# A change to a kernel

A Trainium2 kernel in raw Bass. Each change is traced through the code before it is run; then its result is given, and at the end why.

## The inputs

From the reference program:

~~~python
kernel_name = 'mk_gnn_preln_d4_gnn_r16_dd00a3'
~~~

The reference program's inputs, by name, type and shape:

~~~text
x: float32 [3125, 160]
src: int32 [100000]
dst: int32 [100000]
edge_attr_16: float32 [100000, 16]
edge_attr_3: float32 [100000, 3]
edge_attr_4: float32 [100000, 4]
edge_attr_64: float32 [100000, 64]
edge_attr_8: float32 [100000, 8]
node_vec1: float32 [3125, 1]
L0_gnn_W_skip0: float32 [64, 96]
L0_gnn_W_skip1: float32 [32, 32]
L0_gnn_W_nl0: float32 [64, 64]
L0_gnn_W_nl1: float32 [32, 32]
L0_gnn_W_fc1: float32 [64, 64]
L0_gnn_W_fc2: float32 [64, 224]
L0_gnn_W_out_s: float32 [96, 96]
L0_gnn_W_out_v: float32 [128, 32]
L1_gnn_W_sc_s: float32 [64, 64]
L1_gnn_W_sc_v: float32 [32, 32]
L1_gnn_W1_s: float32 [64, 64]
L1_gnn_W1_v: float32 [32, 32]
L1_gnn_W2_s: float32 [96, 64]
L1_gnn_W2_v: float32 [96, 32]
L1_gnn_W3: float32 [96, 1]
L1_gnn_fcW1: float32 [8, 64]
L1_gnn_fcW2: float32 [64, 192]
L2_gnn_Wfc1: float32 [16, 64]
L2_gnn_Wfc2: float32 [64, 192]
L2_gnn_Wsc0: float32 [64, 64]
L2_gnn_Wsc1: float32 [32, 32]
L2_gnn_Wl1_0: float32 [64, 64]
L2_gnn_Wl1_1: float32 [32, 32]
L2_gnn_Wl2_s: float32 [96, 64]
L2_gnn_Wl2_v: float32 [96, 32]
L2_gnn_Wa: float32 [96, 1]
L3_gnn_gamma_s: float32 [64]
L3_gnn_beta_s: float32 [64]
L3_gnn_gamma_v: float32 [32]
L3_gnn_Ws_src: float32 [64, 64]
L3_gnn_Wv_src: float32 [32, 32]
L3_gnn_Ws_dst: float32 [64, 64]
L3_gnn_Wv_dst: float32 [32, 32]
L3_gnn_W_rbf: float32 [16, 224]
L3_gnn_W_alpha: float32 [96, 64]
L3_gnn_alpha_dot: float32 [1, 4, 16]
L3_gnn_Ws_val: float32 [96, 64]
L3_gnn_Wv_val: float32 [128, 32]
L3_gnn_Wg: float32 [64, 32]
L3_gnn_w2_ss: float32 [64]
L3_gnn_w2_sv: float32 [64]
L3_gnn_w2_vs: float32 [32]
L3_gnn_w2_vv0: float32 [32]
L3_gnn_w2_vv1: float32 [32]
L3_gnn_Ws_vlin: float32 [96, 64]
L3_gnn_Wv_vlin: float32 [128, 32]
L3_gnn_Wps: float32 [64, 64]
L3_gnn_Wpv: float32 [32, 32]
~~~

## The kernel

This version passes the check below. Parts that the changes do not touch are left out, as marked.

~~~python
import itertools
import math
from contextlib import ExitStack
import concourse.bass as bass
from concourse import mybir
ALU = mybir.AluOpType
ACT = mybir.ActivationFunctionType
AX = mybir.AxisListType.X
F32 = mybir.dt.float32
I32 = mybir.dt.int32
I16 = mybir.dt.int16
P = 128
NODES, DIM = 3125, 160
SLOTS = 25
# ... lines 15 to 23 left out
HALF = 13
HALVES = ((0, HALF), (HALF, SLOTS))
# ... lines 26 to 29 left out
S, V = 64, 32
# ... lines 31 to 60 left out
def unrolled(count, stages):
    ahead, behind = min(lag for lag, _ in stages), max(lag for lag, _ in stages)
    for i in range(ahead, count + behind):
        for lag, stage in stages:
            if 0 <= i - lag < count:
                stage(i - lag)
def among_first(g, n):
    return isinstance(g, int) and g < n
def build(nc, a, out, layers=(0, 1, 2, 3)):
    with ExitStack() as ctx:
# ... lines 71 to 104 left out
        def carve():
            at = [0]
            def get(*dims, dt=F32):
                n = math.prod(dims)
# ... lines 109 to 112 left out
                v = v[:, 0:math.prod(dims)]
# ... lines 114 to 121 left out
        bank = ctx.enter_context(nc.psum_tensor("bank", [P, 8, 512], F32))
# ... lines 123 to 161 left out
        one = {n: sem(n) for n in (
            "blocks_zeroed", "weights_ready", "gate_weights_mm", "weights_whole",
            "keys_narrowed", "root_asked", "root_done", "table_in",
            "norm_ends", "normed", "h_ready", "h_turned", "h_in_sbuf", "h_mm", "h_out", "table_done", "sum_ready", "x_ready",
# ... lines 166 to 168 left out
            "scalars_in0", "scalars_in1", "hidden_mm", "hidden_out", "weights_mm", "rows_out", "messages_done",
            "sums_mm", "sums_added", "acc_zeroed", "acc_whole", "acc_turned", "acc_in_sbuf", "acc_mm", "acc_out",
# ... lines 171 to 187 left out
        def edge_views():
# ... lines 189 to 196 left out
            v.turned = g(2, GROUP, P)
# ... lines 198 to 222 left out
        def node_views():
# ... lines 224 to 228 left out
            v.small = g(8, SLOTS)
# ... lines 230 to 235 left out
        Nv = node_views()
        def l3_views():
# ... lines 238 to 252 left out
            v.turns = g(2, GROUP, 9)
# ... lines 254 to 326 left out
        def _(sp):
            n = 0
            def load(dst, src):
                nonlocal n
                sp.dma_start(dst, src).then_inc(loaded, 16)
# ... lines 332 to 334 left out
            load(src_i[:, 0:TILES], a["src"])
# ... lines 336 to 354 left out
            def table_out(l):
                tables = ((node_table[l], fore[:, 0:SLOTS * DIM].rearrange("p (j c) -> p j c", j=SLOTS)),) if l < 3 else \
                    ((src_table, fore[:, 0:SLOTS * DIM].rearrange("p (j c) -> p j c", j=SLOTS)), (dst_table, skip[:, :, 0:DIM]))
                for j0, j1 in HALVES:
                    sp.wait_ge(s.h_out, l * SLOTS + j1)
                    for table, rows in tables:
                        sp.dma_start(table.rearrange("(j p) c -> p j c", p=P)[:, j0:j1, :], rows[:, j0:j1, :]).then_inc(s.table_done, 16)
# ... lines 362 to 407 left out
            def sums_in(j):
                if j >= DEPTH:
                    sp.wait_ge(s.sum_ready, j - DEPTH + 1)
                for c in range(CHAINS):
                    sp.dma_start(Nv.car[:, j % DEPTH, c * 480:(c + 1) * 480],
                                 src_sum[c][j * P:(j + 1) * P, :]).then_inc(carried[j % DEPTH], 16)
            barrier(sp, "sp")
            unrolled(ALL_GROUPS, [(-2, edge_keys), (0, edge_scalars)])
            barrier(sp, "sp")
            unrolled(SLOTS, [(0, sums_in)])
            for l in (1, 2):
                table_out(l)
                barrier(sp, "sp")
                unrolled(ALL_GROUPS, [(0, scalars(l))])
                barrier(sp, "sp")
            if 3 in layers:
# ... lines 424 to 436 left out
                unrolled(GROUPS, [(0, rbf), (5, keep_h)])
# ... lines 438 to 459 left out
                unrolled(ALL_GROUPS, [(0, load_h)])
# ... lines 461 to 463 left out
            sp.dma_start(out[0:HALF * P].rearrange("(j p) c -> p j c", p=P), x[:, 0:HALF, :]).then_inc(moved, 16)
            sp.wait_ge(s.x_ready, 2)
            sp.dma_start(out[HALF * P:whole * P].rearrange("(j p) c -> p j c", p=P), x[:, HALF:whole, :]).then_inc(moved, 16)
# ... lines 467 to 470 left out
        def _(pool):
# ... lines 472 to 512 left out
            unrolled(ALL_GROUPS, [(0, scatter)])
            barrier(pool, "pool")
            for l in (1, 2):
# ... lines 516 to 518 left out
                unrolled(ALL_GROUPS, [(0, gathers_by_src(l))])
                barrier(pool, "pool")
            if 3 in layers:
# ... lines 522 to 532 left out
                unrolled(GROUPS, [(0, gather_both)])
# ... lines 534 to 546 left out
        def _(act):
            own = Steps()
            def wload(dst, src):
                act.dma_start(dst, src).then_inc(weights_in, 16)
# ... lines 551 to 601 left out
            asked = {"roots": 0, "functions": 0}
            def root(t, v):
                asked["roots"] += 1
                act.wait_ge(s.root_asked, asked["roots"])
                act.activation(t, v, ACT.Sqrt).then_inc(s.root_done, 1)
            def function(t, v, of, by=1.0):
                asked["functions"] += 1
                act.wait_ge(s.function_asked, asked["functions"])
                act.activation(t, v, of, scale=by).then_inc(s.function_done, 1)
            root(U.j, U.n2)
            barrier(act, "act")
            def roots(l, j0, j1):
                for row in (0,) if l < 3 else (0, 2, 4):
                    root(stats[:, 8, j0:j1], stats[:, row, j0:j1])
            def features(l):
                at = l * SLOTS
                def stage(j):
                    b = j % 4
                    act.wait_ge(s.normed, 2 * l + (1 if j < HALF else 2))
                    if j >= 4:
                        act.wait_ge(s.h_turned, at + j - 3)
                    if l < 3:
                        act.activation(Nv.h[:, b, 0:S], x[:, j, 0:S], ACT.Relu, bias=stats[:, 1, j:j + 1], scale=stats[:, 0, j:j + 1])
                        act.activation(Nv.h[:, b, S:DIM].rearrange("p (i m) -> p m i", i=3),
                                       x[:, j, S:DIM].rearrange("p (m i) -> p m i", i=3), ACT.Relu,
                                       bias=stats[:, 1, j:j + 1], scale=stats[:, 0, j:j + 1]).then_inc(s.h_ready, 1)
                    else:
                        act.activation(Nv.h[:, b, :], fore[:, j * DIM:(j + 1) * DIM], ACT.Copy).then_inc(s.h_ready, 1)
                return stage
            def features_turned(l):
                at = l * SLOTS
                def stage(j):
                    turn, _, buffer, deep = prep_places(l, j)
                    act.wait_ge(s.h_turned, at + j + 1)
                    if j >= deep:
                        act.wait_ge(s.h_mm, at + j - deep + 1)
                    scalars, vectors = bank[0:64, turn, 0:128], bank[0:96, turn, 128:256]
                    if l < 3:
                        act.activation(Nv.hT[0:64, buffer, 0, :], scalars, ACT.Copy)
                        act.activation(Nv.hT[0:96, buffer, 1, :], vectors, ACT.Copy).then_inc(s.h_in_sbuf, 1)
                    else:
                        act.activation(Nv.hT[0:64, buffer, 0, :], scalars, ACT.Identity, bias=beta_s[:], scale=gamma_s[:])
# ... lines 644 to 652 stand in the diff
                if g >= 2:
                    act.wait_ge(s.fc_mm, 2 * g - 2)
                act.activation(E.hid[0:64, b, :], bank[0:64, 0, :], ACT.Relu).then_inc(s.hid_out, 1)
            def fc_out(g):
                b = g % 2
                if g >= 2:
                    act.wait_ge(s.edges_done, g - 1)
                for i in range(2):
                    act.wait_ge(s.fc_mm, 2 * g + i + 1)
                    act.activation(E.w[:, b, 2 * i:2 * i + 2, :].rearrange("p t c -> p (t c)"), bank[:, 1, 0:448], ACT.Copy).then_inc(s.fc_out, 1)
            def run_out(g):
                b, f = g % 2, SPEC[0]["f"]
                for t in range(GROUP):
                    n = g * GROUP + t
                    if g >= 2:
                        act.wait_ge(put[t], (g - 1) * 16)
                    act.wait_ge(s.run_mm, n + 1)
                    act.activation(E.run[:, b, t * f:(t + 1) * f], bank[:, 6 + n % 2, 0:f], ACT.Copy).then_inc(s.run_out, 1)
            def hidden_out(l):
                at = (l - 1) * ALL_GROUPS
                def stage(g):
# ... lines 674 to 680 left out
            def rows_by_y0(l):
                at = (l - 1) * ALL_GROUPS
                def stage(g):
# ... lines 684 to 690 left out
                    last.then_inc(s.rows_out, 1)
                return stage
            def sums_turned(l):
                at = l * SLOTS
                vec, top = SPEC[l]["vec"], 64 if l == 3 else 96
                def stage(j):
                    turn, _, buffer, deep = post_places(l, j)
                    act.wait_ge(s.acc_turned, at + j + 1)
                    if j >= deep:
                        act.wait_ge(s.acc_mm, at + j - deep + 1)
                    act.activation(Nv.hT[0:top, buffer, 0, :], bank[0:top, turn, 0:128], ACT.Copy)
                    act.activation(Nv.hT[0:vec, buffer, 1:4, :], bank[0:vec, turn, 128:512].rearrange("p (i n) -> p i n", i=3),
                                   ACT.Copy).then_inc(s.acc_in_sbuf, 1)
                return stage
            def sums_out(l):
                conv = conv_view(l)
                def stage(j):
                    place = post_places(l, j)[1]
                    act.wait_ge(s.acc_mm, l * SLOTS + j + 1)
                    by = {1: attr, 2: rcnt}[l][:, j:j + 1] if l in (1, 2) else 1.0
                    act.activation(conv[:, j, :], bank[:, place, 0:OUT_WIDTH[l]], ACT.Copy, scale=by).then_inc(s.acc_out, 1)
                return stage
            def post_windows(l):
                unrolled(SLOTS, [(0, sums_turned(l)), (2, sums_out(l))])
            def after_first():
                turned, out = sums_turned(0), sums_out(0)
                ready, ready_turned = features(1), features_turned(1)
                for j in range(HALF):
                    turned(j)
                    out(j)
                function(skip[:, 0:HALF, 0:96], conv_view(0)[:, 0:HALF, 0:96], ACT.Sigmoid)
                roots(1, 0, HALF)
                ready(0)
                for i in range(SLOTS - HALF):
                    turned(HALF + i)
                    ready(i + 1)
                    ready_turned(i)
                    out(HALF + i)
                ready_turned(HALF - 1)
                function(skip[:, HALF:SLOTS, 0:96], conv_view(0)[:, HALF:SLOTS, 0:96], ACT.Sigmoid)
                roots(1, HALF, SLOTS)
                ready(HALF)
                for j in range(HALF, SLOTS):
                    if j + 1 < SLOTS:
# ... lines 735 to 746 stand in the diff
                act.wait_ge(put[t], ALL_GROUPS * 16)
            barrier(act, "act")
            after_first()
            for l in (1, 2):
                barrier(act, "act")
                unrolled(ALL_GROUPS, [(-1, rows_by_y0(l)), (-3, hidden_out(l))])
                barrier(act, "act")
                if l == 1:
                    after_second()
            if 3 in layers:
                post_windows(2)
                prep(3)
                barrier(act, "act")
                def m1_turned(h):
                    act.wait_ge(s.m1_turned, h + 1)
                    act.activation(T.t1[:, h % 2], bank[:, 1:3, 0:384], ACT.Copy).then_inc(s.m1_in_sbuf, 1)
                def weights_by_y0_3(h):
                    b, at = h // 2 % 2, h % 2 * 2
                    act.wait_ge(s.w3_mm, h + 1)
                    for t in range(2):
                        act.activation(T.w[:, b, at + t, 0:96], bank[:, 0, t * 256:t * 256 + 96], ACT.Copy,
# ... lines 768 to 792 left out
                unrolled(TILES // 2, [(-3, m1_turned), (1, linear_out), (-3, values_out), (0, m2_turned),
# ... lines 794 to 824 left out
                unrolled(ALL_GROUPS, [(-1, spread), (0, places)])
# ... lines 826 to 828 left out
                post_windows(3)
                barrier(act, "act")
        @block.tensor
        def _(pe):
# ... lines 833 to 836 left out
            def features_turns(l):
                def stage(j):
                    turn, _, _, deep = prep_places(l, j)
                    pe.wait_ge(s.h_ready, l * SLOTS + j + 1)
                    if j >= deep:
                        pe.wait_ge(s.h_in_sbuf, l * SLOTS + j - deep + 1)
                    for i, (c0, w) in enumerate([(0, 64), (64, 96)]):
                        last = nc.tensor.transpose(bank[0:w, turn, i * P:(i + 1) * P], Nv.h[:, j % 4, c0:c0 + w], ident[:])
                    last.then_inc(s.h_turned, 1)
                return stage
            def features_products(l):
                def stage(j):
                    _, place, buffer, deep = prep_places(l, j)
                    pe.wait_ge(s.h_in_sbuf, l * SLOTS + j + 1)
                    if j >= deep:
                        pe.wait_ge(s.h_out, l * SLOTS + j - deep + 1)
                    o = bank[:, place, :]
                    if l == 0:
                        to_s, to_v = o[:, 0:160], o[:, 160:352]
                    else:
                        both = o[:, 0:320].rearrange("p (a c) -> p a c", a=2)
                        to_s, to_v = both[:, :, 0:S], both[:, :, S:DIM]
                    nc.tensor.matmul(to_s, Nv.hT[0:64, buffer, 0, :], wt[f"in_s{l}"][:], start=True, stop=True)
                    nc.tensor.matmul(to_v, Nv.hT[0:96, buffer, 1, :], wt[f"in_v{l}"][:], start=True, stop=True).then_inc(s.h_mm, 1)
                return stage
            warmed = itertools.count(1)
            def products_on_x(count):
                for _ in range(count):
                    nc.tensor.matmul(bank[:, OUT_BANKS[3], 0:480], ident[:], x[:, 0:3, :].rearrange("p j c -> p (j c)"),
                                     start=True, stop=True)
            def warm():
# ... lines 868 to 875 stand in the diff
                if g:
                    pe.wait_ge(s.hid_out, g)
                nc.tensor.matmul(bank[0:64, 0, :], wt["fc1_0"][:], E.attr[0:64, b, :], start=True, stop=True).then_inc(s.hid_mm, 1)
            def edge_weights(i):
                def stage(g):
                    b = g % 2
                    pe.wait_ge(s.hid_out, g + 1)
                    if g or i:
                        pe.wait_ge(s.fc_out, 2 * g + i)
                    for t in range(2):
                        at = (2 * i + t) * P
                        last = nc.tensor.matmul(bank[:, 1, t * 224:(t + 1) * 224], E.hid[0:64, b, at:at + P], wt["fc2_0"][:],
                                                start=True, stop=True)
                    last.then_inc(s.fc_mm, 1)
                return stage
            table = fore[:, 0:SLOTS * DIM].rearrange("p (j c) -> p j c", c=DIM)
            held = [pe.alloc_register(f"pe_held{i}") for i in range(16)]
            def window_rows(u):
                if u >= UNITS:
                    return table[:, u - UNITS + 1, :]
                if u % 16 == 0:
# ... lines 897 to 900 left out
            def rows_by_dst(g):
# ... lines 902 to 905 left out
                for i in range(2):
                    rows = window_rows(2 * g + i)
                    for t in (2 * i, 2 * i + 1):
                        last = nc.tensor.matmul(rows_mm(b)[:, t, 0:DIM], E.turned[:, b, t, :], rows, start=True, stop=True)
# ... lines 910 to 957 left out
            def sums_turns(l):
                vec = SPEC[l]["vec"]
                top = 64 if l == 3 else 96
                def stage(j):
                    turn, _, _, deep = post_places(l, j)
                    if l == 0:
                        pe.wait_ge(s.sum_ready, j + 1)
                        rows = Nv.sum[:, j % 2, :]
# ... lines 966 to 974 left out
            def sums_products(l):
                vec, out_s = SPEC[l]["vec"], SPEC[l]["out_s"]
                top = 64 if l == 3 else 96
                def stage(j):
                    _, place, buffer, deep = post_places(l, j)
                    pe.wait_ge(s.acc_in_sbuf, l * SLOTS + j + 1)
                    if j >= deep:
                        pe.wait_ge(s.acc_out, l * SLOTS + j - deep + 1)
                    o = bank[:, place, :]
                    last = nc.tensor.matmul(o[:, 0:out_s], Nv.hT[0:top, buffer, 0, :], wt[f"out_s{l}"][:], start=True, stop=True)
                    for i in range(3):
                        last = nc.tensor.matmul(o[:, out_s + V * i:out_s + V * (i + 1)], Nv.hT[0:vec, buffer, 1 + i, :], wt[f"out_v{l}"][:],
                                                start=True, stop=True)
                    if l in (1, 2):
                        last = nc.tensor.matmul(o[:, 160:161], Nv.hT[0:96, buffer, 0, :], wt[f"out_a{l}"][:], start=True, stop=True)
                    last.then_inc(s.acc_mm, 1)
                return stage
            def post_windows(l):
                unrolled(SLOTS, [(0, sums_turns(l)), (2, sums_products(l))])
            def after_first():
                turns, products = sums_turns(0), sums_products(0)
                ready, ready_products = features_turns(1), features_products(1)
                for j in range(HALF):
                    turns(j)
                    products(j)
                for i in range(SLOTS - HALF):
                    turns(HALF + i)
                    ready(i)
                    products(HALF + i)
                    ready_products(i)
                ready(HALF - 1)
                ready_products(HALF - 1)
                pe.wait_ge(s.h_out, SLOTS + HALF)
                warm()
# ... lines 1009 to 1015 stand in the diff
            after_first()
            for l in (1, 2):
                barrier(pe, "pe")
                unrolled(ALL_GROUPS, [(0, sums_by_window(l)), (-2, weights_by_hidden(l)), (-3, hidden_by_scalars(l))])
                barrier(pe, "pe")
                post_windows(l)
                if l == 1:
                    prep(2)
            if 3 in layers:
                prep(3)
                barrier(pe, "pe")
                def edge_w3(h):
                    g, b, at = h // 2, h // 2 % 2, h % 2 * 2
                    if at == 0:
                        pe.wait_ge(s.rbf_in1 if b else s.rbf_in0, 16 * (g // 2 + 1))
                    if h:
                        pe.wait_ge(s.w3_out, h)
                    for t in range(2):
                        last = nc.tensor.matmul(bank[:, 0, t * 256:t * 256 + 224], T.rb[0:16, b, (at + t) * P:(at + t + 1) * P],
                                                wt["rbf"][:], start=True, stop=True)
                    last.then_inc(s.w3_mm, 1)
# ... lines 1037 to 1072 left out
                unrolled(TILES // 2, [(-3, turn_m1), (1, linear), (-3, values), (0, turn_m2), (-6, edge_w3)])
# ... lines 1074 to 1121 left out
                unrolled(ALL_GROUPS, [(0, attended)])
                barrier(pe, "pe")
                products_on_x(WARM)
                post_windows(3)
                barrier(pe, "pe")
        @block.vector
        def _(dve):
# ... lines 1129 to 1137 left out
            asked = {"roots": 0, "functions": 0}
# ... lines 1139 to 1143 left out
            def inverse_root(v, width, eps, t, r):
                V_.tensor_scalar(v, v, 1.0 / width, eps, ALU.mult, ALU.add).then_inc(dve_own, c.step())
                asked_of_act(s.root_asked, s.root_done, "roots")
# ... lines 1147 to 1248 left out
                    scale(f"{w}{l}", down)
                scale(f"out_a{l}", down * (0.1 if l == 1 else 1.0))
            scale("rbf", r3, 160, 192)
            scale("rbf", r2, 192, 224)
            for at, rows, col, by in ((64, 32, 0, r3), (96, 32, 1, r2), (32, 32, 2, r2), (96, 32, 2, r2)):
                V_.tensor_scalar(w2[at:at + rows, col:col + 1], w2[at:at + rows, col:col + 1], by, None, ALU.mult).then_inc(dve_own, c.step())
                dve.wait_ge(dve_own, c.n)
            tt(U.j[0:96, 0:64], wt["val_s"][:, 96:160], alpha_dot[0:96], ALU.mult).then_inc(dve_own, c.step())
            dve.wait_ge(dve_own, c.n)
            V_.tensor_reduce(wt["val_s"][:, 160:164], U.j[0:96, 0:64].rearrange("p (h c) -> p h c", h=4), AX, ALU.add).then_inc(dve_own, c.step())
            dve.wait_ge(dve_own, c.n)
            scale("val_s", 0.2, 160, 164)
            V_.tensor_scalar(alpha_dot[:], alpha_dot[:], 0.8, None, ALU.mult).then_inc(dve_own, c.step())
            dve.wait_ge(dve_own, c.n)
            V_.tensor_scalar(wt["lin_s"][:], wt["lin_s"][:], w2[0:96, 0:1], None, ALU.mult).then_inc(dve_own, c.step())
            dve.wait_ge(dve_own, c.n)
            V_.tensor_scalar(wt["lin_x"][:], wt["lin_x"][:], w2[:, 1:2], None, ALU.mult).then_inc(dve_own, c.step())
            dve.wait_ge(dve_own, c.n)
            V_.tensor_scalar(wt["lin_yz"][:], wt["lin_yz"][:], w2[:, 2:3], None, ALU.mult).then_inc(dve_own, c.step())
            dve.wait_ge(dve_own, c.n)
            dve.wait_ge(dve_own, c.n)
# ... lines 1270 to 1294 stand in the diff
                dve.wait_ge(dve_own, c.n)
                if l == 3:
                    tt(hs, xs, bc(scale0, 2, DIM), ALU.mult).then_inc(dve_own, c.step())
                    dve.wait_ge(dve_own, c.n)
                    tt(hs, hs, bc(shift0, 2, DIM), ALU.add).then_inc(dve_own, c.step())
                    dve.wait_ge(dve_own, c.n)
# ... lines 1301 to 1306 stand in the diff
                    mean_var(hs[:, :, 0:S], S, 3, 2, 1e-5, ns, j0, j1)
                    tt(ns, hs[:, :, 0:S], bc(stats[:, 3, j0:j1], 2, S), ALU.subtract).then_inc(dve_own, c.step())
                    dve.wait_ge(dve_own, c.n)
# ... lines 1310 to 1317 stand in the diff
                    dve.wait_ge(dve_own, c.n)
                    inverse_root(stats[:, 4, j0:j1], V, 1e-5, stats[:, 8, j0:j1], stats[:, 9, j0:j1])
                    for i in range(3):
                        tt(nv[:, :, V * i:V * (i + 1)], hv[:, :, i:3 * V:3], bc(stats[:, 4, j0:j1], 2, V), ALU.mult).then_inc(dve_own, c.step())
                        dve.wait_ge(dve_own, c.n)
                dve.wait_ge(dve_own, c.n)
                dve.sem_inc(s.normed, 1)
            def rows_out(l):
                def stage(j):
                    dve.wait_ge(s.h_mm, l * SLOTS + j + 1)
                    o = bank[:, prep_places(l, j)[1], :]
                    row = fore[:, j * DIM:(j + 1) * DIM]
                    if l == 0:
                        V_.tensor_copy(row[:, 0:S], o[:, 0:64])
                        V_.tensor_copy(row[:, S:DIM], o[:, 160:256])
                        V_.tensor_copy(skip[:, j, 0:96], o[:, 64:160])
                        V_.tensor_copy(skip[:, j, 96:192], o[:, 256:352]).then_inc(s.h_out, 1)
                    elif l < 3:
                        V_.tensor_scalar(row, o[:, 0:DIM], attr[:, j:j + 1], None, ALU.mult)
                        V_.tensor_scalar(skip[:, j, 0:DIM], o[:, DIM:2 * DIM], attr[:, j:j + 1], None, ALU.mult).then_inc(s.h_out, 1)
                    else:
                        V_.tensor_copy(row, o[:, 0:DIM])
                        V_.tensor_copy(skip[:, j, 0:DIM], o[:, DIM:2 * DIM]).then_inc(s.h_out, 1)
                return stage
            def prep(l):
                for j0, j1 in HALVES:
                    norm(l, j0, j1)
                unrolled(SLOTS, [(0, rows_out(l))])
            def select(g, to):
                return tt(to, bc(in_window[:, g * GROUP:(g + 1) * GROUP], 2, P), bc(column[:], 1, GROUP), ALU.is_equal)
            def keys_by_place(g):
# ... lines 1349 to 1352 left out
                for t in range(GROUP):
                    u = 2 * g + t // 2
                    last = V_.tensor_scalar(E.turned[:, b, t, :], E.keys[:, g % DEPTH, t, 1, :], place[:, u:u + 1], None, ALU.is_equal)
                last.then_inc(s.turned_keys, 1)
            def edges(g):
# ... lines 1358 to 1370 left out
                xs, xv = rows[:, :, 0:S], rows[:, :, S:DIM].rearrange("p t (i c) -> p t i c", c=V)
# ... lines 1372 to 1381 left out
                tt(t0, w[:, :, 64:128], xs, ALU.mult).then_inc(dve_own, c.step())
# ... lines 1383 to 1401 left out
                tt(msg[:, :, 0:S], w[:, :, 0:64], xs, ALU.mult).then_inc(dve_own, c.step())
# ... lines 1403 to 1419 left out
            def edges_by_window(l):
# ... lines 1421 to 1427 left out
                def stage(g):
# ... lines 1429 to 1434 left out
                    xs, xv = rows[:, :, 0:S], rows[:, :, S:DIM].rearrange("p t (i c) -> p t i c", c=V)
# ... lines 1436 to 1446 left out
                    tt(t0, w[:, :, 96:160], xs, ALU.mult).then_inc(dve_own, c.step())
# ... lines 1448 to 1455 left out
                    dve.wait_ge(s.rows_out, at + g + 1)
# ... lines 1457 to 1459 left out
                    tt(blocks[:, :, :, S:96], bc(w[:, :, S:96], 2, 3), scaled[:, :, S:DIM].rearrange("p t (i c) -> p t i c", c=V),
                       ALU.mult).then_inc(dve_own, c.step())
                    if g:
                        dve.wait_ge(s.sums_added, 2 * at + 2 * g - 1)
                    else:
                        dve.wait_ge(dve_own, parts + 4)
                    tt(msg[:, :, S:96], t2, w[:, :, 160:192], ALU.mult).then_inc(s.messages_done, 1)
                if f == 385:
                    for b in range(2):
                        V_.memset(W.msg[:, b].rearrange("p (t c) -> p t c", c=385)[:, :, 384:385], 1.0).then_inc(dve_own, c.step())
                unrolled(ALL_GROUPS, [(0, stage)])
                add(2 * ALL_GROUPS - 3)
                dve.wait_ge(s.sums_added, 2 * at + 2 * ALL_GROUPS - 2)
                add(2 * ALL_GROUPS - 2)
                dve.wait_ge(s.sums_added, 2 * at + 2 * ALL_GROUPS - 1)
                add(2 * ALL_GROUPS - 1)
                dve.wait_ge(dve_own, c.n)
                dve.sem_inc(dve_own, c.reset())
            def add_to_x(res, j0, j1):
                xs = x[:, j0:j1, :]
                tt(xs[:, :, 0:S], xs[:, :, 0:S], res[:, :, 0:S], ALU.add).then_inc(dve_own, c.step())
# ... lines 1481 to 1487 stand in the diff
                    V_.scalar_tensor_tensor(conv, conv, 1.0 / 32.0, kept, ALU.mult, ALU.add).then_inc(dve_own, c.step())
                    asked_of_act(s.function_asked, s.function_done, "functions")
                    tt(res[:, :, 0:S], conv[:, :, 0:S], kept[:, :, 0:S], ALU.mult).then_inc(dve_own, c.step())
                    for i in range(3):
                        tt(res[:, :, S + V * i:S + V * (i + 1)], conv[:, :, 96 + V * i:128 + V * i], kept[:, :, S:96], ALU.mult).then_inc(dve_own, c.step())
                    dve.wait_ge(dve_own, c.n)
                    add_to_x(res, j0, j1)
                elif l == 1:
                    turns, whole = Nv.small[:, :, j0:j1], Nv.smi[:, j0:j1]
                    V_.tensor_scalar(turns[:, 0, :], conv[:, :, 160], 1.0 / (2 * math.pi), None, ALU.mult).then_inc(dve_own, c.step())
                    dve.wait_ge(dve_own, c.n)
                    V_.tensor_copy(whole, turns[:, 0, :]).then_inc(dve_own, c.step())
                    dve.wait_ge(dve_own, c.n)
                    V_.tensor_copy(turns[:, 1, :], whole).then_inc(dve_own, c.step())
                    dve.wait_ge(dve_own, c.n)
                    tt(turns[:, 2, :], turns[:, 0, :], turns[:, 1, :], ALU.subtract).then_inc(dve_own, c.step())
                    dve.wait_ge(dve_own, c.n)
                    V_.tensor_scalar(turns[:, 3, :], turns[:, 2, :], 0.25, None, ALU.add).then_inc(dve_own, c.step())
                    dve.wait_ge(dve_own, c.n)
                    for _ in range(2):
                        V_.tensor_scalar(turns[:, 6:8, :], turns[:, 2:4, :], 0.5, None, ALU.is_gt).then_inc(dve_own, c.step())
                        dve.wait_ge(dve_own, c.n)
                        tt(turns[:, 2:4, :], turns[:, 2:4, :], turns[:, 6:8, :], ALU.subtract).then_inc(dve_own, c.step())
                        dve.wait_ge(dve_own, c.n)
                        V_.tensor_scalar(turns[:, 6:8, :], turns[:, 2:4, :], -0.5, None, ALU.is_lt).then_inc(dve_own, c.step())
                        dve.wait_ge(dve_own, c.n)
                        tt(turns[:, 2:4, :], turns[:, 2:4, :], turns[:, 6:8, :], ALU.add).then_inc(dve_own, c.step())
                        dve.wait_ge(dve_own, c.n)
                    asked_of_act(s.function_asked, s.function_done, "functions")
# ... lines 1517 to 1523 stand in the diff
                    tt(res, conv[:, :, 0:DIM], conv[:, :, 160:161].broadcast_to([P, j1 - j0, DIM]), ALU.mult).then_inc(dve_own, c.step())
                    dve.wait_ge(dve_own, c.n)
                    tt(res, res, kept[:, :, 0:DIM], ALU.add).then_inc(dve_own, c.step())
                    dve.wait_ge(dve_own, c.n)
                    add_to_x(res, j0, j1)
                else:
                    add_to_x(conv, j0, j1)
            def sums(j):
                f = SPEC[0]["f"]
                dve.wait_ge(carried[j % DEPTH], 16 * CHAINS * (j // DEPTH + 1))
                if j >= 2:
                    dve.wait_ge(s.acc_turned, j - 1)
                car, o = Nv.car[:, j % DEPTH, :], Nv.sum[:, j % 2, 0:f]
                tt(o, car[:, 0:f], car[:, f:2 * f], ALU.add).then_inc(dve_own, c.step())
                tt(car[:, 2 * f:3 * f], car[:, 2 * f:3 * f], car[:, 3 * f:4 * f], ALU.add).then_inc(dve_own, c.step())
                dve.wait_ge(dve_own, c.n)
                tt(o, o, car[:, 2 * f:3 * f], ALU.add).then_inc(s.sum_ready, 1)
            def after_first():
                out = rows_out(1)
                for j in range(HALF):
                    sums(j)
                tail(0, 0, HALF)
                norm(1, 0, HALF)
                for i in range(SLOTS - HALF):
                    sums(HALF + i)
                    out(i)
                out(HALF - 1)
                tail(0, HALF, SLOTS)
                norm(1, HALF, SLOTS)
                for j in range(HALF, SLOTS):
                    out(j)
            def sums_whole(l):
                if l == 2:
                    V_.tensor_scalar(rcnt[:], acc_view(2)[:, :, 384], 1.0, None, ALU.max).then_inc(dve_own, c.step())
                    dve.wait_ge(dve_own, c.n)
                    V_.reciprocal(rcnt[:], rcnt[:]).then_inc(dve_own, c.step())
                    dve.wait_ge(dve_own, c.n)
                    tt(rcnt[:], rcnt[:], attr[:], ALU.mult).then_inc(dve_own, c.step())
                    dve.wait_ge(dve_own, c.n)
                if l == 3:
                    acc = acc_view(3)
                    V_.tensor_scalar(Nv.rden, acc[:, :, 160:164], 1e-16, None, ALU.add).then_inc(dve_own, c.step())
                    dve.wait_ge(dve_own, c.n)
                    V_.reciprocal(Nv.rden, Nv.rden).then_inc(dve_own, c.step())
                    dve.wait_ge(dve_own, c.n)
                    for lo in range(0, 160, V):
                        part = acc[:, :, lo:lo + V].rearrange("p j (h c) -> p j h c", h=4)
                        tt(part, part, bc(Nv.rden, 3, 8), ALU.mult).then_inc(dve_own, c.step())
                    dve.wait_ge(dve_own, c.n)
# ... lines 1573 to 1582 stand in the diff
            prep(0)
            done_with_own()
            barrier(dve, "dve")
            unrolled(ALL_GROUPS, [(-2, keys_by_place), (0, edges)])
            dve.wait_ge(dve_own, c.n)
            dve.sem_inc(dve_own, c.reset())
            barrier(dve, "dve")
            after_first()
            done_with_own()
            for l in (1, 2):
                barrier(dve, "dve")
                edges_by_window(l)
                barrier(dve, "dve")
                if l == 1 or 3 in layers:
                    after_windows(l)
                    done_with_own()
            if 3 in layers:
                barrier(dve, "dve")
                def planes(ap):
                    return ap.rearrange("p t (i c) -> p t i c", i=3)
                q, u, nine = T.nine[:, :, 0:3, :], planes(T.u), T.nine
                def nine_products(v, g):
                    tt(nine.rearrange("p t (r i) c -> p t r i c", r=3), bc(v, 2, 3),
                       bc(T.turns[:, g % 2].rearrange("p t (r i) -> p t r i", r=3), 4, V), ALU.mult).then_inc(dve_own, c.step())
# ... lines 1607 to 1609 left out
                def m1(g):
# ... lines 1611 to 1617 left out
                    V_.tensor_copy(T.turns[:, b].rearrange("p t (r i) -> p t r i", r=3), windows_of_y).then_inc(dve_own, c.step())
                    turned = c.n
# ... lines 1620 to 1624 left out
                    dve.wait_ge(dve_own, turned)
# ... lines 1626 to 1684 left out
                unrolled(GROUPS, [(-1, m1), (0, m2), (2, edge_out)])
# ... lines 1686 to 1808 left out
                unrolled(ALL_GROUPS, [(0, weigh)])
# ... lines 1810 to 1817 left out
                for j0, j1 in HALVES:
                    tail(3, j0, j1)
# ... lines 1820 to 1832 left out
def laid_out(inputs):
# ... lines 1834 to 1843 left out
    for name in ("src", "dst"):
# ... lines 1845 to 1877 left out
~~~

## The check

Each version is built for the chip and then run in the instruction-level simulator with its race detector on. The run must end, and the outputs must be finite and agree with the reference within bounds. A version can fail by a data race, a semaphore race, a deadlock, NaN or inf, wrong values, a read of memory that it has not written, or a refusal by the build. The simulator fills memory that was never written with NaN and refuses most reads of bytes that still belong to an earlier tile.

## Change 1, to the kernel above

~~~diff
--- before.py
+++ after.py
@@ -644,9 +644,10 @@
                         act.activation(Nv.hT[0:96, buffer, 1, :], vectors, ACT.Copy, scale=gamma_v[:]).then_inc(s.h_in_sbuf, 1)
                 return stage
             def prep(l):
+                ready, ready_turned = features(l), features_turned(l)
                 for j0, j1 in HALVES:
                     roots(l, j0, j1)
-                unrolled(SLOTS, [(-1, features(l)), (0, features_turned(l))])
+                    unrolled(j1 - j0, [(-1, lambda i: ready(j0 + i)), (0, lambda i: ready_turned(j0 + i))])
             def relu_out(g):
                 b = g % 2
                 act.wait_ge(s.hid_mm, g + 1)
@@ -735,12 +736,32 @@
                         ready(j + 1)
                     ready_turned(j)
             def after_second():
-                post_windows(1)
-                for j0, j1 in HALVES:
-                    function(Nv.small[:, 4:6, j0:j1], Nv.small[:, 2:4, j0:j1], ACT.Sin, 2 * math.pi)
-                    roots(2, j0, j1)
-                unrolled(SLOTS, [(-1, features(2)), (0, features_turned(2))])
-            prep(0)
+                turned, out = sums_turned(1), sums_out(1)
+                ready, ready_turned = features(2), features_turned(2)
+                for i in range(SLOTS + 2):
+                    if i < SLOTS:
+                        turned(i)
+                    if i >= 2:
+                        out(i - 2)
+                    if i == HALF + 5:
+                        function(Nv.small[:, 4:6, 0:HALF], Nv.small[:, 2:4, 0:HALF], ACT.Sin, 2 * math.pi)
+                roots(2, 0, HALF)
+                ready(0)
+                for j in range(HALF):
+                    if j + 1 < HALF:
+                        ready(j + 1)
+                    ready_turned(j)
+                    if j == 2:
+                        function(Nv.small[:, 4:6, HALF:SLOTS], Nv.small[:, 2:4, HALF:SLOTS], ACT.Sin, 2 * math.pi)
+                roots(2, HALF, SLOTS)
+                ready(HALF)
+                for j in range(HALF, SLOTS):
+                    if j + 1 < SLOTS:
+                        ready(j + 1)
+                    ready_turned(j)
+            for j0, j1 in HALVES:
+                roots(0, j0, j1)
+            unrolled(SLOTS, [(-1, features(0)), (0, features_turned(0))])
             barrier(act, "act")
             unrolled(ALL_GROUPS, [(0, run_out), (-2, fc_out), (-3, relu_out)])
             for t in range(GROUP):
@@ -868,8 +889,13 @@
                 pe.wait_ge(s.norm_ends, next(warmed))
                 products_on_x(WARM)
             def prep(l):
+                turns, products = features_turns(l), features_products(l)
+                pe.wait_ge(s.acc_out, l * SLOTS)
                 warm()
-                unrolled(SLOTS, [(0, features_turns(l)), (2, features_products(l))])
+                unrolled(HALF, [(0, turns), (2, products)])
+                pe.wait_ge(s.h_out, l * SLOTS + HALF)
+                warm()
+                unrolled(SLOTS - HALF, [(0, lambda i: turns(HALF + i)), (2, lambda i: products(HALF + i))])
             def hidden(g):
                 b = g % 2
                 pe.wait_ge(s.attr_in1 if b else s.attr_in0, arrived(g, 2))
@@ -1009,7 +1035,8 @@
                 for j in range(HALF, SLOTS):
                     ready(j)
                     ready_products(j)
-            prep(0)
+            warm()
+            unrolled(SLOTS, [(0, features_turns(0)), (2, features_products(0))])
             barrier(pe, "pe")
             unrolled(ALL_GROUPS, [(0, sums), (-2, edge_weights(0)), (-2, rows_by_dst), (-2, edge_weights(1)), (-3, hidden)])
             barrier(pe, "pe")
@@ -1270,25 +1297,33 @@
             dve.sem_inc(dve_own, c.reset())
             barrier(dve, "dve")
             big = Nv.big.rearrange("p (j c) -> p j c", c=DIM)
-            def mean_var(src, width, mean, rstd, eps, scratch, j0, j1, ends=False):
+            def mean_var(src, width, mean, rstd, eps, scratch, j0, j1, ends=False, among=None):
                 m, r = stats[:, mean, j0:j1], stats[:, rstd, j0:j1]
                 V_.tensor_reduce(m, src, AX, ALU.add).then_inc(dve_own, c.step())
+                if among:
+                    among()
                 dve.wait_ge(dve_own, c.n)
                 V_.tensor_scalar(m, m, 1.0 / width, None, ALU.mult).then_inc(dve_own, c.step())
                 dve.wait_ge(dve_own, c.n)
                 if ends:
                     dve.sem_inc(s.norm_ends, 1)
                 tt(scratch, src, bc(m, 2, width), ALU.subtract).then_inc(dve_own, c.step())
+                if among:
+                    among()
                 dve.wait_ge(dve_own, c.n)
                 tt(scratch, scratch, scratch, ALU.mult).then_inc(dve_own, c.step())
+                if among:
+                    among()
                 dve.wait_ge(dve_own, c.n)
                 V_.tensor_reduce(r, scratch, AX, ALU.add).then_inc(dve_own, c.step())
+                if among:
+                    among()
                 dve.wait_ge(dve_own, c.n)
                 inverse_root(r, width, eps, stats[:, 8, j0:j1], stats[:, 9, j0:j1])
-            def norm(l, j0, j1):
+            def norm(l, j0, j1, among=None):
                 xs, hs = x[:, j0:j1, :], big[:, j0:j1, :]
                 scale0, shift0 = stats[:, 0, j0:j1], stats[:, 1, j0:j1]
-                mean_var(xs, DIM, 1, 0, 1e-5, hs, j0, j1, ends=j1 == SLOTS and l < 3)
+                mean_var(xs, DIM, 1, 0, 1e-5, hs, j0, j1, ends=l == 2 or j1 == SLOTS and l < 3, among=among)
                 tt(shift0, shift0, scale0, ALU.mult).then_inc(dve_own, c.step())
                 dve.wait_ge(dve_own, c.n)
                 V_.tensor_scalar(shift0, shift0, -1.0, None, ALU.mult).then_inc(dve_own, c.step())
@@ -1301,6 +1336,8 @@
                     V_.tensor_scalar(hs, hs, 0.0, None, ALU.max).then_inc(dve_own, c.step())
                     dve.wait_ge(dve_own, c.n)
                     tt(xs, xs, hs, ALU.add).then_inc(dve_own, c.step())
+                    if among:
+                        among()
                     dve.wait_ge(dve_own, c.n)
                     normed = fore[:, j0 * DIM:j1 * DIM].rearrange("p (j c) -> p j c", c=DIM)
                     ns, nv = normed[:, :, 0:S], normed[:, :, S:DIM]
@@ -1310,8 +1347,7 @@
                     tt(ns, ns, bc(stats[:, 2, j0:j1], 2, S), ALU.mult).then_inc(dve_own, c.step())
                     dve.wait_ge(dve_own, c.n)
                     hv = hs[:, :, S:DIM]
-                    if j1 == SLOTS:
-                        dve.sem_inc(s.norm_ends, 1)
+                    dve.sem_inc(s.norm_ends, 1)
                     tt(nv, hv, hv, ALU.mult).then_inc(dve_own, c.step())
                     dve.wait_ge(dve_own, c.n)
                     V_.tensor_reduce(stats[:, 4, j0:j1], nv, AX, ALU.add).then_inc(dve_own, c.step())
@@ -1481,7 +1517,7 @@
                 for i in range(3):
                     tt(xs[:, :, S + i:DIM:3], xs[:, :, S + i:DIM:3], res[:, :, S + V * i:S + V * (i + 1)], ALU.add).then_inc(dve_own, c.step())
                 dve.wait_ge(dve_own, c.n)
-            def tail(l, j0, j1):
+            def tail(l, j0, j1, among=None):
                 dve.wait_ge(s.acc_out, l * SLOTS + j1)
                 conv, res, kept = conv_view(l)[:, j0:j1, :], big[:, j0:j1, :], skip[:, j0:j1, :]
                 if l == 0:
@@ -1517,7 +1553,11 @@
                     tt(res, kept[:, :, 0:DIM], bc(turns[:, 5, :], 2, DIM), ALU.mult).then_inc(dve_own, c.step())
                     tt(conv[:, :, 0:DIM], conv[:, :, 0:DIM], bc(turns[:, 4, :], 2, DIM), ALU.mult).then_inc(dve_own, c.step())
                     dve.wait_ge(dve_own, c.n)
+                    if among:
+                        among()
                     tt(res, res, conv[:, :, 0:DIM], ALU.add).then_inc(dve_own, c.step())
+                    if among:
+                        among()
                     dve.wait_ge(dve_own, c.n)
                     add_to_x(res, j0, j1)
                 elif l == 2:
@@ -1573,10 +1613,16 @@
                 dve.sem_inc(s.acc_whole, 1)
             def after_windows(l):
                 sums_whole(l)
-                for j0, j1 in HALVES:
-                    tail(l, j0, j1)
-                    norm(l + 1, j0, j1)
-                unrolled(SLOTS, [(0, rows_out(l + 1))])
+                mapped, out = iter(range(HALF)), rows_out(l + 1)
+                def among():
+                    for j in itertools.islice(mapped, 2):
+                        out(j)
+                tail(l, 0, HALF)
+                norm(l + 1, 0, HALF)
+                tail(l, HALF, SLOTS, among if l == 1 else None)
+                norm(l + 1, HALF, SLOTS, among)
+                for j in itertools.chain(mapped, range(HALF, SLOTS)):
+                    out(j)
             def done_with_own():
                 dve.wait_ge(dve_own, c.n)
                 dve.sem_inc(dve_own, c.reset())
~~~

### Trace

1. Hunks in order.
 - ACT `prep`: roots and features run half by half. It touches `root_asked`, `normed`, `Nv.h`, `Nv.hT`.
 - ACT `after_second`: first Sin at `i == HALF + 5`, second Sin after `ready_turned(2)`, second-half roots after the first 13 features. The layer 0 body is written inline.
 - PE `prep`: a wait on `acc_out`, two `warm()` calls, a wait on `h_out`. The layer 0 body is inline.
 - DVE `mean_var`, `norm`, `tail`: an `among` callback. `norm_ends` is now raised in both halves for l = 2 and l = 3.
 - DVE `after_windows`: `rows_out` of slots 0 to 12 is mixed into the second half's work. It touches `fore`, `skip`, `h_mm`, `h_out`.

2. Do `norm_ends` and `warmed` still pair? Increments: l=0 gives 1 (`j1 == SLOTS`), l=1 gives 1, l=2 gives 2 (`ends=l == 2 or ...`), l=3 gives 2 (the unconditional `sem_inc`; its first `mean_var` has ends false). The total is 6. Waits: the inline warm takes 1, `after_first` 2, `prep(2)` 3 and 4, `prep(3)` 5 and 6. Each wait names the increment of its own layer, in `prep(2)` and `prep(3)` that of its own half, and one engine makes them all, in order. They pair.

3. Does `warm` race on `x[:, 0:3, :]`? For l=2 the third increment follows `add_to_x` of half 0 and a wait on `dve_own`. For l=3 the write `tt(xs, xs, hs, ALU.add)` of half 0 is waited on before the increment. Half 1 writes only slots 13 and up. The next write of slots 0 to 2 lies beyond a barrier. No overlap in bytes.

4. Does `warm` collide in bank `OUT_BANKS[3]`? The first warm follows `acc_out >= l * SLOTS` (50, then 75), so every ACT read of the post windows has ended. The second follows `h_out >= 63` or 88, so all 13 DVE reads have ended. `h_out` of slot 12 implies its `h_mm`, hence `h_in_sbuf`, so ACT's reads of the turn banks have ended too. `turns(13)` is issued after the warm on the same engine. This matters because the Trainium skill says two engines in one bank and quadrant raise an error; these waits separate them.

5. Layer 1 to 2, order of ACT against DVE. At i=18 ACT has issued `out(16)`; the first Sin waits for DVE's ask, and DVE needs `acc_out >= 38`, that is `out(12)`, issued at i=14. DVE asks without further help. ACT then finishes 25 outs and does `roots(2, 0, HALF)`, then `normed` reaches 5.
 The second Sin follows `ready_turned(2)`, which needs `turns(2)` and at most `products(0)` if deep is 2; neither needs `h_out`. DVE's second ask needs `acc_out >= 50`, already met. The function asks are 3 and 4 in both engines' order.

6. Can the rows placed by `among` wait in a cycle with the second-half root? For l=1, `tail` makes 2 calls and `mean_var` 4, so slots 0 to 11 are out before `inverse_root`. Of the features, PE's `products(11)` needs those of the first half only, and ACT supplies those before `roots(2, HALF, SLOTS)`. ACT's `ready_turned(12)` needs `h_mm` of an earlier slot, which needs an `h_out` no higher than 12. Then the root is served, and slot 12 goes out in the chain. PE waits for 63 only after `products(12)`, so nothing that DVE needs sits behind that wait.

7. Layer 2 to 3 has fewer places: `tail(2, HALF, SLOTS, None)` makes no call, and `mean_var` makes 4, so 8 rows are out when DVE asks for the second half's first root. ACT serves it only after `ready_turned(12)`. That needs `h_mm` of slot 12-deep, whose product needs 13-2*deep rows out.
 - deep = 4: 5 rows, met. `turns(12)` follows `products(9)`, which needs 10-4 = 6, met.
 - deep = 3: 7 rows, met.
 - deep = 2: 9 rows, not met, and the three engines would hang.
 The body of `prep_places` is left out. `OUT_BANKS[3]` shows a list of at least four output banks, and `Nv.h` has four buffers, so a depth of 4 is suggested for the plain prep. The suspicion is not confirmed by printed lines. After that root, the call at `tt(xs, xs, hs, ...)` places slots 8 and 9, by which time ACT has finished the first half; slots 10 to 12 follow at the end.

8. Does an early row overwrite live data? `rows_out(2)` writes `fore` columns 0 to 2079 and `skip[:, 0:13]`. The second-half tail reads `skip[:, 13:]`, `big[:, 13:]` and `conv_view(1)[:, 13:]`. The place of `conv_view` is left out; even if it began at the start of `fore` with rows of 161, slot 13 would begin at 2093. For l=3, `fore` slot j is ACT's input and then the output; `h_mm` of slot j follows ACT's read through `h_ready` and PE. The second half's `normed` begins at column 2080. Disjoint.

9. Does the earlier Sin let DVE write `big` while PE still reads sums? After the first Sin, DVE writes `big[:, 0:13]` while post windows of slots 18 and up run. The passing layer 2 already had `norm(3, 0, HALF)` write `big` after `acc_out >= 63` alone, beside PE's later windows, so `big` is clear of `acc_view(2)`. Whether `acc_view(1)` shares that place is not printed. `Nv.small` columns of the two halves are disjoint.

10. Does `among` disturb `dve_own`? The row copies increment only `h_out`. Each call stands after a `then_inc(c.step())` and before the matching wait, or between waits, and writes none of the pending operands. `c.n` does not move. The tail's first call comes after a wait, harmless too.

11. Buffers on ACT: `ready(j)` for j >= 4 waits on `h_turned`, `hT` waits on `h_mm`, and the first `hT` uses follow all outs, hence all `acc_mm`. In `prep(3)` the lambdas are called within their own iteration, so `j0` is right: half 1 covers 13 to 24, with `ready` one ahead.

12. The SP side: `table_out(2)` may start at `h_out` 63 while later rows are written; its read covers slots 0 to 12 only, and for l=3 likewise for `skip`. It closes on `j0:j1` of HALVES.

13. Weighing: counts and banks close on printed lines, and so do the bytes but for the places left open in steps 8 and 9. The riskiest new access is the early row write into `fore` and `skip` beside the second-half tail, closed by the slot ranges and by `dve.wait_ge(s.h_mm, ...)`. The open risk is the hang of step 7, which needs a depth of 2 or less in layer 3; the four output banks speak against it. The forecast is a pass, with deadlock next.

Verdict before the run: it passes the check (chance of passing: 77 in 100).

### Result

The version passed the check. It also gave the right result on a Trainium2 chip.

## Why change 1 passed

A near version failed with a data race:

~~~text
PsumBankConflict: PSUM bank conflict (core 0): PE WRITE(bank) and the earlier Activation READ(bank) both use PSUM bank 7, partitions 0-31, and nothing orders them: the earlier instruction is Activation instruction #2940 and engine PE is only synchronized with Activation instructions through #2938.
Prior Instruction I-16827 : ACT Activation wait:S[acc_mm]>=49 out=[dt.float32@fore_set+3703:[[5600, 128], [1, 161]]] in=[dt.float32@bank_set+3584:[[4096, 128], [1, 161]], 0, dt.float32@attr_set+23:[[25, 128], [1, 1]], 0] func=ActivationFunctionType.Copy  update:S[acc_out]++1
[cut]
~~~

From that version to this one:

~~~diff
--- before.py
+++ after.py
@@ -891,4 +891,5 @@
             def prep(l):
                 turns, products = features_turns(l), features_products(l)
+                pe.wait_ge(s.acc_out, l * SLOTS)
                 warm()
                 unrolled(HALF, [(0, turns), (2, products)])
~~~

The easiest break is the first `warm()` of `prep(2)`. `ends=l == 2 or ...` now raises `norm_ends` after the mean of the first half, and DVE reached it through `tail`, which waits only for `acc_out` 38 (25 + 13) and for the first Sin, which ACT runs after `out(16)`. In the earlier kernel the increment came with `j1 == SLOTS`, behind a wait for 50, so it also ordered PE's `products_on_x` after ACT's last `sums_out`.

The added `pe.wait_ge(s.acc_out, l * SLOTS)` restores that order for layer 2, with 50.

The near version differs by that line alone. Its message names an ACT read of bank 7 with `wait:S[acc_mm]>=49`, `attr_set+23` and `fore_set+3703` (23 × 161): `sums_out(1)` for slot 23. PE was ordered only through #2938, two before #2940. That is likely `turned(24)`, known from `acc_in_sbuf`; the PE write can only be a product of `warm()`, since the first transpose after it in `prep(2)` waits for `h_ready`, which ACT raises after all its outs.

The rule is in the message and on the PSUM skill page: two engines must not touch one bank and quadrant unordered. `pe.wait_ge(s.h_out, l * SLOTS + HALF)` likewise guards the second warm-up; its removal was not run.

The trace in hindsight. Step 4 decided it: it names the bank hazard and both waits, and its 50, 75, 63 and 88 recount correctly. Step 7 rested on the unprinted depth and on a guess from `OUT_BANKS[3]`; its 8 rows and its need of 13 minus twice the depth recount correctly, and the pass settles that no hang occurs. Step 8 left the place of `conv_view` open; the message now shows rows of 161 with slot 23 at 3703, so its start is 0 in `fore_set` and slot 13 begins at 2093, past column 2079, if `fore` is that buffer. Step 9 left open whether `acc_view(1)` shares `big`; the passing run found no race there.

To carry over. When a change signals a warm-up matmul earlier, work out which reads of its PSUM bank the old, later signal had also ordered, and check that something else still orders them before it, such as a wait on those reads' own semaphore.
